# A change to a kernel

A Trainium2 kernel in raw Bass. Each change is traced through the code before it is run; then its result is given, and at the end why.

## The inputs

From the reference program:

~~~python
kernel_name = 'mk_xattn_ffn_d1_seqx_r4_c53b2c'
~~~

The reference program's inputs, by name, type and shape:

~~~text
x: float32 [4, 512, 512]
ctx_512: float32 [4, 512, 128]
L0_xattn_Wq: float32 [128, 128]
L0_xattn_Wk: float32 [128, 128]
L0_xattn_gamma_raw: float32 []
L0_ffn_w_gate: float32 [2048, 512]
L0_ffn_w_up: float32 [2048, 512]
L0_ffn_w_down: float32 [512, 2048]
~~~

## The kernel

This version passes the check below. Parts that the changes do not touch are left out, as marked.

~~~python
from contextlib import ExitStack
import concourse.bass as bass
from concourse import mybir
P = 128
F32 = mybir.dt.float32
BF16 = mybir.dt.bfloat16
I32 = mybir.dt.int32
I8 = mybir.dt.int8
ALU = mybir.AluOpType
ACT = mybir.ActivationFunctionType
AX = mybir.AxisListType
RMAX = bass.bass_isa.ReduceOp.max
MAGIC = 12582912.0
BIG = 3.0e38
HEADS, TOP_K_RATIO = 4, 0.3
LN_EPS, RMS_EPS, Q_EPS = 1e-5, 1e-6, 1e-5
def build(nc, x, ctx_h, Wq, Wk, gamma_raw, w_gate, w_up, w_down, out):
    B, N, D = x.shape
    DM = ctx_h.shape[2]
    F = w_gate.shape[0]
    NT = N // P
    KD = D // P
    NU = F // 512
    KF = F // P
    TILES = B * NT
    GROUP = 2048
    K_TOP = max(1, int(N * TOP_K_RATIO))
    SIM_SCALE = 1.0 / (float(DM // HEADS) ** 0.5 * HEADS)
    AIM = K_TOP - 4.5
    START_Z = 0.525
    STEPS = (1 / 170, 1 / 250, 1 / 250, 1 / 500)
    LAST_STEP = 24
    LEAD = 9
    BISECTIONS = 300
    assert NT == 4 and DM == P and NU == 4 and N == D == 512
    with ExitStack() as stack:
        def sb(name, shape, dt=F32):
            return stack.enter_context(nc.sbuf_tensor(name, shape, dt))
        def ps(name, shape, dt=F32):
            return stack.enter_context(nc.psum_tensor(name, shape, dt))
        def sem(name):
            return stack.enter_context(nc.semaphore(name))
        X = sb("X", [P, B, NT, D])
        C = sb("C", [P, B, NT, DM])
# ... lines 45 to 50 left out
        M = sb("M", [P, DM])
# ... lines 52 to 67 left out
        junk_a = S1[:, 3 * F + 1024:4 * F].bitcast(I8).rearrange("p (a f) -> p a f", a=4)
        hT = sb("hT", [P, N])
        GT = sb("GT", [P, N])
        sim = sb("sim", [P, NT, N])
        xc = sb("xc", [P, NT, N])
        sig_a = sb("sig_a", [P, NT, N])
        sig_b = wq_b[:, :, :].rearrange("p a f -> p (a f)").bitcast(F32).rearrange("p (t n) -> p t n", t=NT)
        SIG = [sig_a, sig_a, sig_b, sig_a]
        mask = sb("mask", [P, N])
        below = sb("below", [P, N])
        junk_s = sb("junk_s", [P, NT, N], I8)
        qx = sb("qx", [P, NT, D], BF16)
# ... lines 80 to 82 left out
        bns = sb("bns", [P, NT, 6])
# ... lines 84 to 86 left out
        sd, nthr, thr_t, cs, c_fin, idx, thr, ptmp = (srch[:, k, :] for k in range(8))
# ... lines 88 to 93 left out
        sumx, nmean, ssx, amx, var_x, rr, m_x, dx, inv_x, qsx, su_x = (xs[:, k, :] for k in range(11))
# ... lines 95 to 103 left out
        G = [ps(f"G{k}", [P, 512]) for k in range(2)]
        U = [ps(f"U{k}", [P, 512]) for k in range(2)]
        DN = ps("DN", [P, 512])
        AT = ps("AT", [P, 512])
        SIM = ps("SIM", [P, 512])
        TR = ps("TR", [P, 512])
        TRB = [TR, AT]
# ... lines 111 to 138 left out
        cnt_act = sem("cnt_act")
        miss_ready = sem("miss_ready")
        flag_ready = sem("flag_ready")
        a_ready = sem("a_ready")
# ... lines 143 to 146 left out
        ssx_ready = sem("ssx_ready")
# ... lines 148 to 152 left out
        qx_ready = sem("qx_ready")
# ... lines 154 to 167 left out
        W_ORDER = [(0, 2, 1, 3), (2, 3, 0, 1), (0, 1, 2, 3)]
        STAGE = [S0, S1, S0]
        block = stack.enter_context(nc.Block())
        def attention_slot(attn, slot):
            for a in range(1, B):
                k = slot + LEAD - NU * NT * (a - 1)
                if 0 <= k <= LAST_STEP:
                    attn(a, k)
        @block.sync
        def _(sp):
# ... lines 178 to 203 left out
            def xq(a):
                for j in range(NT):
                    sp.wait_ge(qx_ready, NT * a + j + 1)
                    if a:
                        sp.wait_ge(u_psum, NU * (NT * (a - 1) + j + 1))
                    sp.dma_start_transpose(xqT[:, j], qx[:, j, :]).then_inc(xqT_ready[j], 16)
            def store(i):
                sp.wait_ge(final_done, i + 1)
                b, t = divmod(i, NT)
                sp.dma_start(out[b, t * P:(t + 1) * P, :], X[:, b, t, :]).then_inc(s_out, 16)
# ... lines 214 to 230 left out
        def _(pe):
            def pre(a):
                if a >= 2:
                    pe.wait_ge(x1_ready, NT * (a - 1))
                for j in range(NT):
                    last = nc.tensor.transpose(AT[:, j * P:(j + 1) * P], C[:, a, j, :], identf[:, :])
                last.then_inc(ctxT_psum, 1)
            def pre_g(a):
                pe.wait_ge(hT_ready, a + 1)
                nc.tensor.matmul(AT[:, :], M[:, :], hT[:, :], start=True, stop=True).then_inc(gt_psum, 1)
            def sims(a, js):
                for j in js:
                    if j == 0:
                        pe.wait_ge(GT_ready, a + 1)
                    if NT * a + j:
                        pe.wait_ge(sim_ready, NT * a + j)
                    nc.tensor.matmul(SIM[:, :], GT[:, j * P:(j + 1) * P], hT[:, :],
                                     start=True, stop=True).then_inc(sim_psum, 1)
            def a_transposes(a, js):
                pe.wait_ge(a_ready, NT * a + NT)
                for j in js:
                    if j == 1 and a + 1 < B:
                        pe.wait_ge(GT_ready, a + 2)
                    if NT * a + j >= 2:
                        pe.wait_ge(x1_ready, NT * a + j - 1)
                    for s in range(NT):
                        last = nc.tensor.transpose(TRB[j % 2][:, s * P:(s + 1) * P], SIG[a][:, s, j * P:(j + 1) * P],
                                                   identf[:, :])
                    last.then_inc(aT_psum, 1)
            def attn_mid(a, k):
                if k in (1, 2):
                    sims(a, (2 * k - 1,))
            def attn(a, k):
                if k in (0, 1):
                    sims(a, (2 * k,))
                elif k == 9 and a + 1 < B:
                    pre(a + 1)
                elif k == 11 and a + 1 < B:
                    pre_g(a + 1)
                elif k in (18, 19):
                    a_transposes(a, (2 * k - 36, 2 * k - 35))
            def gate_up(i, n):
                b, t = divmod(i, NT)
                u = NU * i + n
                if n == 0:
                    pe.wait_ge(xqT_ready[t], 16 * (b + 1))
                if u >= 2:
                    pe.wait_ge(silu_done, u - 1)
                for k in range(KD):
                    last = nc.tensor.matmul(G[u % 2][:, :], xqT[:, t, k, :], WgT[:, 4 * n:4 * n + 4, k, :],
                                            start=(k == 0), stop=(k == KD - 1))
                last.then_inc(g_psum, 1)
                attention_slot(attn_mid, u)
                if u >= 2:
                    pe.wait_ge(mul_done, u - 1)
                for k in range(KD):
                    last = nc.tensor.matmul(U[u % 2][:, :], xqT[:, t, k, :], WuT[:, 4 * n:4 * n + 4, k, :],
                                            start=(k == 0), stop=(k == KD - 1))
                last.then_inc(u_psum, 1)
            def down(i):
                pe.wait_ge(hqT_ready[i % 2], 16 * (i // 2 + 1))
                if i:
                    pe.wait_ge(final_done, i)
                for k in range(KF):
                    last = nc.tensor.matmul(DN[:, :], hqT[:, i % 2, k, :], WdT[:, k, :],
                                            start=(k == 0), stop=(k == KF - 1))
                last.then_inc(down_psum, 1)
            pe.wait_ge(s_small, 48)
            pe.wait_ge(s_const, 5)
            nc.tensor.matmul(TR[:, 0:DM], wqk[:, 0, :], wqk[:, 1, :], start=True, stop=True).then_inc(s_m, 1)
            pe.wait_ge(s_ctx, 16)
            pre(0)
# ... lines 303 to 305 left out
            def w_total(w):
                pe.wait_ge(s_wabs, 4 * (w + 1))
                if w:
                    pe.wait_ge(s_wscale, w)
                nc.tensor.matmul(DN[:, 0:4], onesf[:, :], wsum[:, w, :], start=True, stop=True).then_inc(s_wtot, 1)
            w_total(0)
            w_total(1)
            attn(0, 9)
            attn(0, 11)
            attn(0, 18)
            attn(0, 19)
            sims(1, range(NT))
            w_total(2)
            pe.wait_ge(s_wtg[0], 16 * 4)
            pe.wait_ge(s_wtg[1], 16 * 4)
            for i in range(TILES):
                for n in range(NU):
                    gate_up(i, n)
                    if n == 1 and i >= 2:
                        if i == 2:
                            pe.wait_ge(s_wtg[0], 16 * 6)
                            pe.wait_ge(s_wtg[1], 16 * 6)
# ... lines 328 to 332 left out
        def _(act):
            A = nc.scalar.activation
            def evac_hT(a):
                act.wait_ge(ctxT_psum, a + 1)
                A(hT[:, :], AT[:, :], ACT.Copy).then_inc(hT_ready, 1)
            def evac_GT(a):
                act.wait_ge(gt_psum, a + 1)
                A(GT[:, :], AT[:, :], ACT.Copy).then_inc(GT_ready, 1)
            def sims(a, js):
                for j in js:
                    act.wait_ge(sim_psum, NT * a + j + 1)
                    if a:
                        act.wait_ge(a_ready, NT * (a - 1) + j + 1)
                    if j == 0 and a in (1, 3):
                        act.wait_ge(aT_psum, NT * min(a, 2))
                        act.wait_ge(w_ready, NT * min(a, 2))
                    if j == 0 and a == 2:
                        act.wait_ge(s_wtg[0], 16 * 6)
                        act.wait_ge(s_wtg[1], 16 * 6)
                    A(sim[:, j, :], SIM[:, :], ACT.Copy)
                    A(SIG[a][:, j, :], SIM[:, :], ACT.Tanh, scale=0.5).then_inc(sim_ready, 1)
            def counts(a, r):
                act.wait_ge(thr_act, 4 * a + r + 1)
                if (a, r) in ((1, 0), (2, 1), (3, 1)):
                    act.wait_ge(ssx_ready, NT * a)
                for j in range(NT):
                    A(junk_s[:, j, :], sim[:, j, :], ACT.Sign, bias=nthr[:, j:j + 1],
                      accum_out=cs[:, j:j + 1]).then_inc(cnt_act, 1)
            def x_squares(a):
                if 1 <= a < B - 1:
                    act.wait_ge(cnt_act, NT * (4 * (a + 1) + 1))
                for j in range(NT):
                    act.wait_ge(xc_ready, NT * a + j + 1)
                    A(junk_s[:, j, :], xc[:, j, :], ACT.Square, accum_out=ssx[:, j:j + 1]).then_inc(ssx_ready, 1)
            def attn_first(a, k):
                if k in (1, 2):
                    sims(a, (2 * k - 2,))
                elif k == 10 and a + 1 < B:
                    evac_hT(a + 1)
                elif k == 12 and a + 1 < B:
                    evac_GT(a + 1)
            def attn(a, k):
                if k in (1, 2):
                    sims(a, (2 * k - 1,))
                elif k in (4, 6, 8, 10):
                    counts(a, (k - 4) // 2)
                elif k == 21:
                    x_squares(a)
            def silu(i, n):
                b, t = divmod(i, NT)
                u = NU * i + n
                act.wait_ge(g_psum, u + 1)
                if n == 0:
                    act.wait_ge(xcoef, b + 1)
                if u >= 2:
                    act.wait_ge(mul_done, u - 1)
                A(sg[:, u % 2, :], G[u % 2][:, :], ACT.Silu, scale=gsc[:, b % 2, t:t + 1]).then_inc(silu_done, 1)
            def squares(i, half):
                act.wait_ge(mul_done, NU * i + 2 * half + 2)
                if i >= 4 and half == 0:
                    act.wait_ge(hcoef, i - 3)
                A(junk_a[:, 2 * (i % 2) + half, :], h[:, i % 2, half * 1024:(half + 1) * 1024], ACT.Square,
                  accum_out=ssh[:, i % 4, half:half + 1]).then_inc(ssh_ready, 1)
            def scale_h(i):
                act.wait_ge(hcoef, i + 1)
                if i:
                    act.wait_ge(hq_ready, i)
                A(yh, h[:, i % 2, :], ACT.Identity, bias=halfc[:, 3:4],
                  scale=qh[:, i % 4:i % 4 + 1]).then_inc(yh_ready, 1)
            def w_abs(w, groups):
                for g in groups:
                    act.wait_ge(s_win[w][g], 16)
                    A(junk_w[:, g, :], STAGE[w][:, g * GROUP:(g + 1) * GROUP], ACT.Abs,
                      accum_out=wsum[:, w, g:g + 1]).then_inc(s_wabs, 1)
            def w_scale(w, groups):
                act.wait_ge(s_wscale, w + 1)
                for g in groups:
                    seg = STAGE[w][:, g * GROUP:(g + 1) * GROUP]
                    A(seg, seg, ACT.Identity, bias=halfc[:, 3:4], scale=ws[:, w:w + 1]).then_inc(s_wy_act, 1)
            act.wait_ge(s_small, 48)
            A(gam[:, 1:2], gam[:, 0:1], ACT.Tanh, scale=0.5).then_inc(s_gam, 1)
            act.wait_ge(s_m, 1)
            A(M[:, :], TR[:, 0:DM], ACT.Copy, scale=SIM_SCALE).then_inc(s_msb, 1)
            evac_hT(0)
            evac_GT(0)
            sims(0, range(NT))
            act.wait_ge(s_const, 5)
            counts(0, 0)
            w_abs(0, (0, 1))
# ... lines 422 to 428 left out
            w_scale(1, (0, 1))
            evac_hT(1)
            evac_GT(1)
            w_abs(2, (0, 1))
            sims(1, range(NT))
            x_squares(0)
            w_abs(2, (2, 3))
            counts(1, 0)
            counts(1, 1)
            counts(1, 2)
            for i in range(TILES):
                for n in range(NU):
                    attention_slot(attn_first, NU * i + n)
                    silu(i, n)
# ... lines 443 to 452 left out
        def _(dve):
            V = nc.vector
            def sim_stats(a, js):
                for j in js:
                    dve.wait_ge(sim_ready, NT * a + j + 1)
                    V.bn_stats(bns[:, j, :], sim[:, j, :])
                dve.drain()
                for j in js:
                    last = V.bn_aggr(mvs[:, j, :], bns[:, j, :])
                last.then_inc(simstat, 1)
            def x_stats(a, js):
                if js[0] == 0:
                    dve.wait_ge(s_xin[a], 16)
                for j in js:
                    V.bn_stats(bnx[:, j, :], X[:, a, j, :])
                dve.drain()
                for j in js:
                    last = V.bn_aggr(mvx[:, j, :], bnx[:, j, :])
                last.then_inc(xstat, 1)
            chain = [0]
            def mark(ins):
                ins.then_inc(dve_step, 1)
                chain[0] += 1
                return chain[0]
            def rank_count(j, t_col):
                return mark(V.tensor_scalar(mask[:, :], sim[:, j, :], t_col, None, ALU.is_ge, ALU.add,
                                            accum_out=c_fin[:, j:j + 1]))
            def rank_below(j):
                return mark(V.scalar_tensor_tensor(below[:, :], mask[:, :], -BIG, sim[:, j, :], ALU.mult, ALU.add))
            def rank_max(j):
                return mark(V.max(m8[:, j, :], below[:, :]))
            def rank(a, j, between):
                if j == 0:
                    dve.wait_ge(thr_dve, a + 1)
                n = rank_count(j, thr_t[:, j:j + 1])
                between()
                dve.wait_ge(dve_step, n)
                n = rank_below(j)
                dve.wait_ge(dve_step, n)
                rank_max(j)
            def note_misses(a):
                V.tensor_scalar(idx, c_fin, AIM, None, ALU.subtract)
                dve.drain()
                V.tensor_reduce(miss[:, 0:1], idx, AX.X, ALU.max, apply_absolute_value=True)
                dve.drain()
                V.tensor_scalar(miss[:, 1:2], miss[:, 0:1], 4.0, None, ALU.is_gt).then_inc(miss_ready, 1)
            def threshold(a):
                V.tensor_scalar(idx, c_fin, -1.0, float(K_TOP - 1), ALU.mult, ALU.add)
# ... lines 501 to 509 left out
            def masked(a, js):
                for j in js:
                    dve.wait_ge(sig_ready, NT * a + j + 1)
                    V.scalar_tensor_tensor(SIG[a][:, j, :], sim[:, j, :], thr[:, j:j + 1], SIG[a][:, j, :],
                                           ALU.is_ge, ALU.mult).then_inc(a_ready, 1)
            def x1(a, js):
                for j in js:
                    dve.wait_ge(w_ready, NT * a + j + 1)
                    dve.wait_ge(aT_psum, NT * a + j + 1)
                    V.scalar_tensor_tensor(X[:, a, j, :], TRB[j % 2][:, :], 1.0, X[:, a, j, :], ALU.mult, ALU.add,
                                           accum_out=sumx[:, j:j + 1]).then_inc(x1_ready, 1)
            def x_absmax(a, js):
                for j in js:
                    dve.wait_ge(xc_ready, NT * a + j + 1)
                    V.tensor_reduce(amx[:, j:j + 1], xc[:, j, :], AX.X, ALU.max, apply_absolute_value=True)
                dve.drain()
            def x_coef(a):
                dve.wait_ge(rr_ready, a + 1)
                V.tensor_tensor(m_x, rr, amx, ALU.mult)
                dve.drain()
                V.tensor_scalar(dx, m_x, Q_EPS, 1.0 / 127.0, ALU.max, ALU.mult)
                dve.drain()
                V.reciprocal(inv_x, dx)
                dve.drain()
                V.tensor_tensor(qsx, rr, inv_x, ALU.mult).then_inc(qsx_ready, 1)
                V.tensor_scalar(gsc[:, a % 2, :], dx, wm[:, 0:1], None, ALU.mult)
                V.tensor_scalar(usc[:, a % 2, :], dx, wm[:, 1:2], None, ALU.mult)
                dve.drain()
                V.scalar_tensor_tensor(su2[:, a % 2, :], usc[:, a % 2, :], 1.0 / F, usc[:, a % 2, :],
                                       ALU.mult, ALU.mult).then_inc(xcoef, 1)
            def attn(a, k, between=None):
                if k in (2, 3):
                    sim_stats(a, (2 * k - 4, 2 * k - 3))
                elif k in (5, 6):
                    x_stats(a, (2 * k - 10, 2 * k - 9))
                elif k in (11, 12, 13, 14):
                    rank(a, k - 11, between or (lambda: None))
                    if k == 14:
                        dve.drain()
                        note_misses(a)
                elif k == 16:
                    general_path(a)
                    threshold(a)
                    masked(a, (0, 1))
                elif k == 17:
                    masked(a, (2, 3))
                elif k in (19, 20):
                    x1(a, (2 * k - 38, 2 * k - 37))
                elif k in (21, 22):
                    x_absmax(a, (2 * k - 42, 2 * k - 41))
                elif k == 23:
                    x_coef(a)
            def general_path(a):
                dve.wait_ge(flag_ready, a + 1)
                missed = dve.value_load(flag[0:1, 0:1].bitcast(I32))
                lo, hi, mid, c, up, dl, dr = (brk[:, k:k + 1] for k in range(7))
                with dve.If(missed != 0):
                    for j in range(NT):
                        V.tensor_reduce(lo, sim[:, j, :], AX.X, ALU.min)
                        V.tensor_reduce(hi, sim[:, j, :], AX.X, ALU.max)
                        V.tensor_reduce(dl, sim[:, j, :], AX.X, ALU.max, apply_absolute_value=True)
                        dve.drain()
                        V.tensor_scalar(dl, dl, 1e-6, 1e-37, ALU.mult, ALU.add)
                        dve.drain()
                        V.tensor_tensor(hi, dl, hi, ALU.add)
                        dve.drain()
                        with dve.Fori(0, BISECTIONS):
                            V.tensor_scalar(dl, lo, 0.5, None, ALU.mult)
                            dve.drain()
                            V.scalar_tensor_tensor(mid, hi, 0.5, dl, ALU.mult, ALU.add)
                            dve.drain()
                            V.tensor_scalar(mask[:, :], sim[:, j, :], mid, None, ALU.is_ge, ALU.add, accum_out=c)
                            dve.drain()
                            V.tensor_scalar(up, c, float(K_TOP), None, ALU.is_ge)
                            V.tensor_scalar(dr, c, float(K_TOP), None, ALU.is_lt)
                            dve.drain()
                            V.copy_predicated(lo, up.bitcast(I32), mid)
                            V.copy_predicated(hi, dr.bitcast(I32), mid)
                            dve.drain()
                        V.tensor_scalar(mask[:, :], sim[:, j, :], hi, None, ALU.is_ge, ALU.add,
                                        accum_out=c_fin[:, j:j + 1])
                        dve.drain()
                        V.scalar_tensor_tensor(below[:, :], mask[:, :], -BIG, sim[:, j, :], ALU.mult, ALU.add)
                        dve.drain()
                        V.max(m8[:, j, :], below[:, :])
                        dve.drain()
            def mul(i, n):
                u = NU * i + n
                dve.wait_ge(silu_done, u + 1)
                dve.wait_ge(u_psum, u + 1)
                if n == 0 and i >= 2:
                    dve.wait_ge(yh_ready, i - 1)
                V.tensor_tensor(h[:, i % 2, n * 512:(n + 1) * 512], U[u % 2][:, :], sg[:, u % 2, :],
                                ALU.mult).then_inc(mul_done, 1)
            def h_absmax(i, n):
                dve.wait_ge(mul_done, NU * i + n + 1)
                V.tensor_reduce(am4[:, i % 4, n:n + 1], h[:, i % 2, n * 512:(n + 1) * 512], AX.X, ALU.max,
                                apply_absolute_value=True)
                if n == NU - 1:
                    dve.drain()
                    V.tensor_reduce(amh[:, i % 4:i % 4 + 1], am4[:, i % 4, :], AX.X, ALU.max).then_inc(amh_ready, 1)
            def final(i):
                b, t = divmod(i, NT)
                dve.wait_ge(down_psum, i + 1)
                dve.wait_ge(hcoef, i + 1)
                V.scalar_tensor_tensor(X[:, b, t, :], DN[:, :], dh[:, i % 4:i % 4 + 1], X[:, b, t, :],
                                       ALU.mult, ALU.add).then_inc(final_done, 1)
            def w_scale(w):
                dve.wait_ge(s_wtot, w + 1)
                V.tensor_reduce(wm[:, w:w + 1], DN[:, 0:4], AX.X, ALU.add)
                dve.drain()
                V.tensor_scalar(wm[:, w:w + 1], wm[:, w:w + 1], 1.0 / (F * D), Q_EPS, ALU.mult, ALU.max)
                dve.drain()
                V.reciprocal(ws[:, w:w + 1], wm[:, w:w + 1]).then_inc(s_wscale, 1)
            w_done = [0]
            def w_abs(w, groups):
                for g in groups:
                    dve.wait_ge(s_win[w][g], 16)
                    V.tensor_reduce(wsum[:, w, g:g + 1], STAGE[w][:, g * GROUP:(g + 1) * GROUP], AX.X, ALU.add,
                                    apply_absolute_value=True).then_inc(s_wabs, 1)
            def w_quant(w, groups):
                for g in groups:
                    n = w_done[0]
                    w_done[0] += 1
                    if w < 2 and g < 2:
                        dve.wait_ge(s_wy_act, 2 * w + g + 1)
                    else:
                        dve.wait_ge(s_wy_pool, (2 * w + g - 1) if w < 2 else (4 + g + 1))
                    if n >= 2:
                        dve.wait_ge(s_wtg[n % 2], 16 * (n // 2))
                    V.tensor_scalar(wq_b[:, n % 2, :], STAGE[w][:, g * GROUP:(g + 1) * GROUP], -MAGIC, 1.0,
                                    ALU.add, ALU.min)
                    dve.drain()
                    V.tensor_scalar(wq_b[:, n % 2, :], wq_b[:, n % 2, :], -1.0, None, ALU.max).then_inc(s_wq, 1)
            attn(0, 2)
            attn(0, 3)
            attn(0, 5)
            attn(0, 6)
            w_abs(0, (2, 3))
            w_scale(0)
            w_quant(0, (0, 2, 1, 3))
            w_abs(1, (2, 3))
            for k in (11, 12, 13):
                attn(0, k)
            w_scale(1)
            attn(0, 14)
            w_quant(1, (2,))
            attn(0, 16)
            attn(0, 17)
            w_quant(1, (3, 0))
            attn(0, 19)
            attn(0, 20)
            w_quant(1, (1,))
            attn(0, 21)
            attn(0, 22)
            attn(0, 23)
            w_scale(2)
            for k in (2, 3, 5, 6):
                attn(1, k)
            for i in range(TILES):
                for n in range(NU):
                    u = NU * i + n
                    mul(i, n)
                    before = (lambda: h_absmax((u - 1) // NU, (u - 1) % NU)) if u else (lambda: None)
                    ranked = any(11 <= u + LEAD - NU * NT * (a - 1) < 15 for a in range(1, B))
                    if not ranked:
                        before()
                    if n == 2 and i >= 2:
                        final(i - 2)
                    attention_slot(lambda a, k: attn(a, k, before), u)
                    if u < 4:
                        w_quant(2, (u,))
# ... lines 682 to 685 left out
        def _(pool):
            G_ = nc.gpsimd
            rsq, root, recip = halfc[:, 0:1], halfc[:, 1:2], halfc[:, 2:3]
            def bc(col, n):
                return col.to_broadcast([P, n])
# ... lines 691 to 702 left out
            pool.drain()
            def sigmoids(a, js):
                for j in js:
                    pool.wait_ge(sim_ready, NT * a + j + 1)
                    G_.tensor_scalar(SIG[a][:, j, :], SIG[a][:, j, :], gam[:, 2:3], gam[:, 2:3],
                                     ALU.mult, ALU.add).then_inc(sig_ready, 1)
            def first_threshold(a):
                pool.wait_ge(simstat, 2 * a + 2)
                G_.tensor_tensor(sd, mvs[:, :, 1], bc(root, NT), ALU.pow)
                pool.drain()
                G_.tensor_scalar(ptmp, sd, -START_Z, 0.0, ALU.mult, ALU.add)
                pool.drain()
                G_.tensor_tensor(nthr, ptmp, mvs[:, :, 0], ALU.subtract).then_inc(thr_act, 1)
            def update(a, r):
                pool.wait_ge(cnt_act, NT * (4 * a + r) + NT)
                g = STEPS[r] / 2
                G_.tensor_scalar(ptmp, cs, N - 2 * AIM, g, ALU.add, ALU.mult)
                pool.drain()
                G_.tensor_tensor(ptmp, ptmp, sd, ALU.mult)
                pool.drain()
                last = G_.tensor_tensor(nthr, nthr, ptmp, ALU.subtract)
                if r < 3:
                    last.then_inc(thr_act, 1)
                else:
                    pool.drain()
                    G_.tensor_scalar(thr_t, nthr, -1.0, 0.0, ALU.mult, ALU.add).then_inc(thr_dve, 1)
            def ln_coef(a):
                pool.wait_ge(xstat, 2 * a + 2)
                G_.tensor_scalar(lnc[:, 3, :], mvx[:, :, 1], LN_EPS, 1.0, ALU.add, ALU.mult)
                pool.drain()
                G_.tensor_tensor(lnc[:, 0, :], lnc[:, 3, :], bc(rsq, NT), ALU.pow)
                pool.drain()
                G_.tensor_scalar(lnc[:, 3, :], lnc[:, 0, :], gam[:, 3:4], 0.0, ALU.mult, ALU.add)
                pool.drain()
                G_.tensor_scalar(lnc[:, 1, :], lnc[:, 3, :], 1.0, 1.0, ALU.mult, ALU.add)
                G_.tensor_tensor(lnc[:, 2, :], lnc[:, 3, :], mvx[:, :, 0], ALU.mult)
                pool.drain()
                G_.tensor_scalar(lnc[:, 2, :], lnc[:, 2, :], -1.0, 0.0, ALU.mult, ALU.add)
                pool.drain()
            def lnx(a, js):
                for j in js:
                    G_.tensor_scalar(X[:, a, j, :], X[:, a, j, :], lnc[:, 1, j:j + 1], lnc[:, 2, j:j + 1],
                                     ALU.mult, ALU.add)
            def add_a(a, js):
                pool.drain()
                for j in js:
                    pool.wait_ge(a_ready, NT * a + j + 1)
                    G_.tensor_tensor(X[:, a, j, :], X[:, a, j, :], SIG[a][:, j, :], ALU.add).then_inc(w_ready, 1)
            def centre(a, js):
                for j in js:
                    pool.wait_ge(x1_ready, NT * a + j + 1)
                    G_.tensor_scalar(nmean[:, j:j + 1], sumx[:, j:j + 1], -1.0 / D, 0.0, ALU.mult, ALU.add)
                    pool.drain()
                    G_.tensor_scalar(xc[:, j, :], X[:, a, j, :], nmean[:, j:j + 1], 1.0,
                                     ALU.add, ALU.mult).then_inc(xc_ready, 1)
            def x_rr(a):
                pool.wait_ge(ssx_ready, NT * a + NT)
                G_.tensor_scalar(var_x, ssx, (1.0 + RMS_EPS) / D, LN_EPS * RMS_EPS, ALU.mult, ALU.add)
                pool.drain()
                G_.tensor_tensor(rr, var_x, bc(rsq, NT), ALU.pow).then_inc(rr_ready, 1)
            def x_round(a, js):
                pool.wait_ge(qsx_ready, a + 1)
                for j in js:
                    G_.tensor_scalar(xc[:, j, :], xc[:, j, :], qsx[:, j:j + 1], MAGIC, ALU.mult, ALU.add)
                    pool.drain()
                    if a:
                        pool.wait_ge(xqT_ready[j], 16 * a)
                    G_.tensor_scalar(qx[:, j, :], xc[:, j, :], -MAGIC, 1.0, ALU.add, ALU.mult).then_inc(qx_ready, 1)
            def any_miss(a):
                pool.wait_ge(miss_ready, a + 1)
                G_.partition_all_reduce(flag[:, 0:1], miss[:, 1:2], P, RMAX).then_inc(flag_ready, 1)
            def attn(a, k):
                if k == 2:
                    sigmoids(a, (0, 1))
                elif k == 3:
                    sigmoids(a, (2, 3))
                    first_threshold(a)
                elif k in (4, 6, 8, 10):
                    update(a, (k - 4) // 2)
                elif k == 7:
                    ln_coef(a)
                elif k in (9, 11):
                    lnx(a, (k - 9, k - 8))
                elif k == 14:
                    any_miss(a)
                elif k in (16, 17):
                    add_a(a, (2 * k - 32, 2 * k - 31))
                elif k in (19, 20):
                    centre(a, (2 * k - 38, 2 * k - 37))
                elif k == 22:
                    x_rr(a)
                elif k in (23, 24):
                    x_round(a, (2 * k - 46, 2 * k - 45))
            def h_coef(i):
                b, t = divmod(i, NT)
                c = i % 4
                su, su2f = usc[:, b % 2, t:t + 1], su2[:, b % 2, t:t + 1]
                v0, v1, r, sr, m, inv = (hsc[:, n:n + 1] for n in range(6))
                if t == 0:
                    pool.wait_ge(xcoef, b + 1)
                pool.wait_ge(ssh_ready, 2 * i + 2)
                G_.tensor_scalar(v0, ssh[:, c, 0:1], su2f, RMS_EPS, ALU.mult, ALU.add)
                pool.drain()
                G_.tensor_scalar(v1, ssh[:, c, 1:2], su2f, v0, ALU.mult, ALU.add)
                pool.drain()
                G_.tensor_tensor(r, v1, rsq, ALU.pow)
                pool.drain()
                G_.tensor_tensor(sr, r, su, ALU.mult)
                pool.drain()
                pool.wait_ge(amh_ready, i + 1)
                G_.tensor_scalar(m, amh[:, c:c + 1], sr, Q_EPS, ALU.mult, ALU.max)
                pool.drain()
                G_.tensor_tensor(inv, m, recip, ALU.pow)
                if i >= 4:
                    pool.wait_ge(final_done, i - 3)
                G_.tensor_scalar(dh[:, c:c + 1], m, 1.0 / 127.0, wm[:, 2:3], ALU.mult, ALU.mult)
                pool.drain()
                G_.tensor_scalar(qh[:, c:c + 1], inv, sr, 127.0, ALU.mult, ALU.mult).then_inc(hcoef, 1)
            def h_round(i):
                pool.wait_ge(yh_ready, i + 1)
                if i >= 2:
                    pool.wait_ge(hqT_ready[i % 2], 16 * (i // 2))
                G_.tensor_scalar(hq[:, i % 2, :], yh, -MAGIC, 1.0, ALU.add, ALU.mult).then_inc(hq_ready, 1)
            def w_scale(w, groups):
                pool.wait_ge(s_wscale, w + 1)
                for g in groups:
                    seg = STAGE[w][:, g * GROUP:(g + 1) * GROUP]
                    G_.tensor_scalar(seg, seg, ws[:, w:w + 1], MAGIC, ALU.mult, ALU.add).then_inc(s_wy_pool, 1)
            attn(0, 2)
            attn(0, 3)
            attn(0, 4)
            w_scale(0, (2,))
            attn(0, 6)
            w_scale(0, (3,))
            attn(0, 7)
            attn(0, 8)
            attn(0, 9)
            attn(0, 10)
            attn(0, 11)
            w_scale(1, (2,))
            attn(0, 14)
            w_scale(1, (3,))
            for k in (16, 17, 19, 20, 22, 23, 24):
                attn(0, k)
            attn(1, 2)
            attn(1, 3)
            attn(1, 4)
            w_scale(2, (0, 1))
            attn(1, 6)
            w_scale(2, (2, 3))
            attn(1, 7)
            attn(1, 8)
            for i in range(TILES):
                for n in range(NU):
                    if n == 1 and i:
                        h_coef(i - 1)
                    if n == 3 and i:
# ... lines 860 to 865 left out
_INS = ["x", "ctx_512", "L0_xattn_Wq", "L0_xattn_Wk", "L0_xattn_gamma_raw", "L0_ffn_w_gate", "L0_ffn_w_up",
        "L0_ffn_w_down"]
def kernel(**inputs):
# ... lines 869 to 874 left out
    for name in _INS:
# ... lines 876 to 879 left out
        args.append(nc.dram_tensor(f"in_{name}", a.shape, _mybir.dt.from_np(a.dtype), kind="ExternalInput").ap())
    shape = arrays["in_x"].shape
    args.append(nc.dram_tensor("out_0", shape, _mybir.dt.float32, kind="ExternalOutput").ap())
# ... lines 883 to 886 left out
~~~

## The check

Each version is built for the chip and then run in the instruction-level simulator with its race detector on. The run must end, and the outputs must be finite and agree with the reference within bounds. A version can fail by a data race, a semaphore race, a deadlock, NaN or inf, wrong values, a read of memory that it has not written, or a refusal by the build. The simulator fills memory that was never written with NaN and refuses most reads of bytes that still belong to an earlier tile. The race detector takes semaphore waits and drains, with what follows from them, as order. Queue order serves between TensorE's matmuls and transposes, except in the row-tile case below; on another engine it does not order a compute instruction's write after an earlier compute instruction's read, whatever the distance. It also counts as data races, when nothing orders them, two engines on one PSUM bank and 32-partition quadrant, reads included; two matmuls from different row tiles of one tiling mode into one bank and quadrant; and two Pool instructions in which different Q7 cores both read or both write the same 16 partitions, the cores being counted from each operand's start partition. A wait on an engine's compute instruction covers its earlier compute instructions. Most reads of SBUF or PSUM bytes last written under another tensor's name are refused, padding included.

## Change 1, to the kernel above

~~~diff
--- before.py
+++ after.py
@@ -29,8 +29,8 @@
     AIM = K_TOP - 4.5
     START_Z = 0.525
     STEPS = (1 / 170, 1 / 250, 1 / 250, 1 / 500)
-    LAST_STEP = 24
-    LEAD = 9
+    LAST_STEP = 23
+    LEAD = 10
     BISECTIONS = 300
     assert NT == 4 and DM == P and NU == 4 and N == D == 512
     with ExitStack() as stack:
@@ -68,8 +68,7 @@
         junk_a = S1[:, 3 * F + 1024:4 * F].bitcast(I8).rearrange("p (a f) -> p a f", a=4)
         hT = sb("hT", [P, N])
         GT = sb("GT", [P, N])
-        sim = sb("sim", [P, NT, N])
-        xc = sb("xc", [P, NT, N])
+        ROWS = [sb(f"rows{k}", [P, NT, N]) for k in range(2)]
         sig_a = sb("sig_a", [P, NT, N])
         sig_b = wq_b[:, :, :].rearrange("p a f -> p (a f)").bitcast(F32).rearrange("p (t n) -> p t n", t=NT)
         SIG = [sig_a, sig_a, sig_b, sig_a]
@@ -258,17 +257,17 @@
                                                    identf[:, :])
                     last.then_inc(aT_psum, 1)
             def attn_mid(a, k):
-                if k in (1, 2):
-                    sims(a, (2 * k - 1,))
+                if k == 20:
+                    a_transposes(a, (2, 3))
             def attn(a, k):
-                if k in (0, 1):
-                    sims(a, (2 * k,))
+                if k < 4:
+                    sims(a, (k,))
+                elif k == 7 and a + 1 < B:
+                    pre(a + 1)
                 elif k == 9 and a + 1 < B:
-                    pre(a + 1)
-                elif k == 11 and a + 1 < B:
                     pre_g(a + 1)
-                elif k in (18, 19):
-                    a_transposes(a, (2 * k - 36, 2 * k - 35))
+                elif k == 18:
+                    a_transposes(a, (0, 1))
             def gate_up(i, n):
                 b, t = divmod(i, NT)
                 u = NU * i + n
@@ -310,10 +309,9 @@
                 nc.tensor.matmul(DN[:, 0:4], onesf[:, :], wsum[:, w, :], start=True, stop=True).then_inc(s_wtot, 1)
             w_total(0)
             w_total(1)
-            attn(0, 9)
-            attn(0, 11)
-            attn(0, 18)
-            attn(0, 19)
+            pre(1)
+            pre_g(1)
+            a_transposes(0, range(NT))
             sims(1, range(NT))
             w_total(2)
             pe.wait_ge(s_wtg[0], 16 * 4)
@@ -321,7 +319,7 @@
             for i in range(TILES):
                 for n in range(NU):
                     gate_up(i, n)
-                    if n == 1 and i >= 2:
+                    if n == 2 and i >= 2:
                         if i == 2:
                             pe.wait_ge(s_wtg[0], 16 * 6)
                             pe.wait_ge(s_wtg[1], 16 * 6)
@@ -341,43 +339,39 @@
             def sims(a, js):
                 for j in js:
                     act.wait_ge(sim_psum, NT * a + j + 1)
-                    if a:
-                        act.wait_ge(a_ready, NT * (a - 1) + j + 1)
+                    if a >= 2:
+                        act.wait_ge(qx_ready, NT * (a - 1))
                     if j == 0 and a in (1, 3):
                         act.wait_ge(aT_psum, NT * min(a, 2))
                         act.wait_ge(w_ready, NT * min(a, 2))
                     if j == 0 and a == 2:
                         act.wait_ge(s_wtg[0], 16 * 6)
                         act.wait_ge(s_wtg[1], 16 * 6)
-                    A(sim[:, j, :], SIM[:, :], ACT.Copy)
+                    A(ROWS[a % 2][:, j, :], SIM[:, :], ACT.Copy)
                     A(SIG[a][:, j, :], SIM[:, :], ACT.Tanh, scale=0.5).then_inc(sim_ready, 1)
             def counts(a, r):
                 act.wait_ge(thr_act, 4 * a + r + 1)
-                if (a, r) in ((1, 0), (2, 1), (3, 1)):
+                if a and r == 0:
                     act.wait_ge(ssx_ready, NT * a)
                 for j in range(NT):
-                    A(junk_s[:, j, :], sim[:, j, :], ACT.Sign, bias=nthr[:, j:j + 1],
+                    A(junk_s[:, j, :], ROWS[a % 2][:, j, :], ACT.Sign, bias=nthr[:, j:j + 1],
                       accum_out=cs[:, j:j + 1]).then_inc(cnt_act, 1)
-            def x_squares(a):
-                if 1 <= a < B - 1:
-                    act.wait_ge(cnt_act, NT * (4 * (a + 1) + 1))
-                for j in range(NT):
+            def x_squares(a, js):
+                for j in js:
                     act.wait_ge(xc_ready, NT * a + j + 1)
-                    A(junk_s[:, j, :], xc[:, j, :], ACT.Square, accum_out=ssx[:, j:j + 1]).then_inc(ssx_ready, 1)
+                    A(junk_s[:, j, :], ROWS[a % 2][:, j, :], ACT.Square, accum_out=ssx[:, j:j + 1]).then_inc(ssx_ready, 1)
             def attn_first(a, k):
-                if k in (1, 2):
-                    sims(a, (2 * k - 2,))
+                if 1 <= k <= 4:
+                    sims(a, (k - 1,))
+                elif k == 8 and a + 1 < B:
+                    evac_hT(a + 1)
                 elif k == 10 and a + 1 < B:
-                    evac_hT(a + 1)
-                elif k == 12 and a + 1 < B:
                     evac_GT(a + 1)
             def attn(a, k):
-                if k in (1, 2):
-                    sims(a, (2 * k - 1,))
-                elif k in (4, 6, 8, 10):
-                    counts(a, (k - 4) // 2)
-                elif k == 21:
-                    x_squares(a)
+                if k in (5, 7, 9, 11):
+                    counts(a, (k - 5) // 2)
+                elif k in (20, 21):
+                    x_squares(a, (2 * k - 40, 2 * k - 39))
             def silu(i, n):
                 b, t = divmod(i, NT)
                 u = NU * i + n
@@ -431,7 +425,7 @@
             evac_GT(1)
             w_abs(2, (0, 1))
             sims(1, range(NT))
-            x_squares(0)
+            x_squares(0, range(NT))
             w_abs(2, (2, 3))
             counts(1, 0)
             counts(1, 1)
@@ -455,7 +449,7 @@
             def sim_stats(a, js):
                 for j in js:
                     dve.wait_ge(sim_ready, NT * a + j + 1)
-                    V.bn_stats(bns[:, j, :], sim[:, j, :])
+                    V.bn_stats(bns[:, j, :], ROWS[a % 2][:, j, :])
                 dve.drain()
                 for j in js:
                     last = V.bn_aggr(mvs[:, j, :], bns[:, j, :])
@@ -474,20 +468,20 @@
                 ins.then_inc(dve_step, 1)
                 chain[0] += 1
                 return chain[0]
-            def rank_count(j, t_col):
-                return mark(V.tensor_scalar(mask[:, :], sim[:, j, :], t_col, None, ALU.is_ge, ALU.add,
+            def rank_count(a, j, t_col):
+                return mark(V.tensor_scalar(mask[:, :], ROWS[a % 2][:, j, :], t_col, None, ALU.is_ge, ALU.add,
                                             accum_out=c_fin[:, j:j + 1]))
-            def rank_below(j):
-                return mark(V.scalar_tensor_tensor(below[:, :], mask[:, :], -BIG, sim[:, j, :], ALU.mult, ALU.add))
+            def rank_below(a, j):
+                return mark(V.scalar_tensor_tensor(below[:, :], mask[:, :], -BIG, ROWS[a % 2][:, j, :], ALU.mult, ALU.add))
             def rank_max(j):
                 return mark(V.max(m8[:, j, :], below[:, :]))
             def rank(a, j, between):
                 if j == 0:
                     dve.wait_ge(thr_dve, a + 1)
-                n = rank_count(j, thr_t[:, j:j + 1])
+                n = rank_count(a, j, thr_t[:, j:j + 1])
                 between()
                 dve.wait_ge(dve_step, n)
-                n = rank_below(j)
+                n = rank_below(a, j)
                 dve.wait_ge(dve_step, n)
                 rank_max(j)
             def note_misses(a):
@@ -510,7 +504,7 @@
             def masked(a, js):
                 for j in js:
                     dve.wait_ge(sig_ready, NT * a + j + 1)
-                    V.scalar_tensor_tensor(SIG[a][:, j, :], sim[:, j, :], thr[:, j:j + 1], SIG[a][:, j, :],
+                    V.scalar_tensor_tensor(SIG[a][:, j, :], ROWS[a % 2][:, j, :], thr[:, j:j + 1], SIG[a][:, j, :],
                                            ALU.is_ge, ALU.mult).then_inc(a_ready, 1)
             def x1(a, js):
                 for j in js:
@@ -521,7 +515,7 @@
             def x_absmax(a, js):
                 for j in js:
                     dve.wait_ge(xc_ready, NT * a + j + 1)
-                    V.tensor_reduce(amx[:, j:j + 1], xc[:, j, :], AX.X, ALU.max, apply_absolute_value=True)
+                    V.tensor_reduce(amx[:, j:j + 1], ROWS[a % 2][:, j, :], AX.X, ALU.max, apply_absolute_value=True)
                 dve.drain()
             def x_coef(a):
                 dve.wait_ge(rr_ready, a + 1)
@@ -538,13 +532,13 @@
                 V.scalar_tensor_tensor(su2[:, a % 2, :], usc[:, a % 2, :], 1.0 / F, usc[:, a % 2, :],
                                        ALU.mult, ALU.mult).then_inc(xcoef, 1)
             def attn(a, k, between=None):
-                if k in (2, 3):
-                    sim_stats(a, (2 * k - 4, 2 * k - 3))
-                elif k in (5, 6):
-                    x_stats(a, (2 * k - 10, 2 * k - 9))
-                elif k in (11, 12, 13, 14):
-                    rank(a, k - 11, between or (lambda: None))
-                    if k == 14:
+                if k in (3, 4):
+                    sim_stats(a, (2 * k - 6, 2 * k - 5))
+                elif k in (8, 9):
+                    x_stats(a, (2 * k - 16, 2 * k - 15))
+                elif k in (12, 13, 14, 15):
+                    rank(a, k - 12, between or (lambda: None))
+                    if k == 15:
                         dve.drain()
                         note_misses(a)
                 elif k == 16:
@@ -555,9 +549,9 @@
                     masked(a, (2, 3))
                 elif k in (19, 20):
                     x1(a, (2 * k - 38, 2 * k - 37))
-                elif k in (21, 22):
-                    x_absmax(a, (2 * k - 42, 2 * k - 41))
-                elif k == 23:
+                elif k == 21:
+                    x_absmax(a, range(NT))
+                elif k == 22:
                     x_coef(a)
             def general_path(a):
                 dve.wait_ge(flag_ready, a + 1)
@@ -565,9 +559,9 @@
                 lo, hi, mid, c, up, dl, dr = (brk[:, k:k + 1] for k in range(7))
                 with dve.If(missed != 0):
                     for j in range(NT):
-                        V.tensor_reduce(lo, sim[:, j, :], AX.X, ALU.min)
-                        V.tensor_reduce(hi, sim[:, j, :], AX.X, ALU.max)
-                        V.tensor_reduce(dl, sim[:, j, :], AX.X, ALU.max, apply_absolute_value=True)
+                        V.tensor_reduce(lo, ROWS[a % 2][:, j, :], AX.X, ALU.min)
+                        V.tensor_reduce(hi, ROWS[a % 2][:, j, :], AX.X, ALU.max)
+                        V.tensor_reduce(dl, ROWS[a % 2][:, j, :], AX.X, ALU.max, apply_absolute_value=True)
                         dve.drain()
                         V.tensor_scalar(dl, dl, 1e-6, 1e-37, ALU.mult, ALU.add)
                         dve.drain()
@@ -578,7 +572,7 @@
                             dve.drain()
                             V.scalar_tensor_tensor(mid, hi, 0.5, dl, ALU.mult, ALU.add)
                             dve.drain()
-                            V.tensor_scalar(mask[:, :], sim[:, j, :], mid, None, ALU.is_ge, ALU.add, accum_out=c)
+                            V.tensor_scalar(mask[:, :], ROWS[a % 2][:, j, :], mid, None, ALU.is_ge, ALU.add, accum_out=c)
                             dve.drain()
                             V.tensor_scalar(up, c, float(K_TOP), None, ALU.is_ge)
                             V.tensor_scalar(dr, c, float(K_TOP), None, ALU.is_lt)
@@ -586,10 +580,10 @@
                             V.copy_predicated(lo, up.bitcast(I32), mid)
                             V.copy_predicated(hi, dr.bitcast(I32), mid)
                             dve.drain()
-                        V.tensor_scalar(mask[:, :], sim[:, j, :], hi, None, ALU.is_ge, ALU.add,
+                        V.tensor_scalar(mask[:, :], ROWS[a % 2][:, j, :], hi, None, ALU.is_ge, ALU.add,
                                         accum_out=c_fin[:, j:j + 1])
                         dve.drain()
-                        V.scalar_tensor_tensor(below[:, :], mask[:, :], -BIG, sim[:, j, :], ALU.mult, ALU.add)
+                        V.scalar_tensor_tensor(below[:, :], mask[:, :], -BIG, ROWS[a % 2][:, j, :], ALU.mult, ALU.add)
                         dve.drain()
                         V.max(m8[:, j, :], below[:, :])
                         dve.drain()
@@ -641,18 +635,18 @@
                                     ALU.add, ALU.min)
                     dve.drain()
                     V.tensor_scalar(wq_b[:, n % 2, :], wq_b[:, n % 2, :], -1.0, None, ALU.max).then_inc(s_wq, 1)
-            attn(0, 2)
             attn(0, 3)
-            attn(0, 5)
-            attn(0, 6)
+            attn(0, 4)
+            attn(0, 8)
+            attn(0, 9)
             w_abs(0, (2, 3))
             w_scale(0)
             w_quant(0, (0, 2, 1, 3))
             w_abs(1, (2, 3))
-            for k in (11, 12, 13):
+            for k in (12, 13, 14):
                 attn(0, k)
             w_scale(1)
-            attn(0, 14)
+            attn(0, 15)
             w_quant(1, (2,))
             attn(0, 16)
             attn(0, 17)
@@ -661,20 +655,21 @@
             attn(0, 20)
             w_quant(1, (1,))
             attn(0, 21)
+            attn(1, 3)
+            attn(1, 4)
             attn(0, 22)
-            attn(0, 23)
             w_scale(2)
-            for k in (2, 3, 5, 6):
-                attn(1, k)
+            attn(1, 8)
+            attn(1, 9)
             for i in range(TILES):
                 for n in range(NU):
                     u = NU * i + n
                     mul(i, n)
                     before = (lambda: h_absmax((u - 1) // NU, (u - 1) % NU)) if u else (lambda: None)
-                    ranked = any(11 <= u + LEAD - NU * NT * (a - 1) < 15 for a in range(1, B))
+                    ranked = any(12 <= u + LEAD - NU * NT * (a - 1) < 16 for a in range(1, B))
                     if not ranked:
                         before()
-                    if n == 2 and i >= 2:
+                    if n == 3 and i >= 2:
                         final(i - 2)
                     attention_slot(lambda a, k: attn(a, k, before), u)
                     if u < 4:
@@ -753,7 +748,7 @@
                     pool.wait_ge(x1_ready, NT * a + j + 1)
                     G_.tensor_scalar(nmean[:, j:j + 1], sumx[:, j:j + 1], -1.0 / D, 0.0, ALU.mult, ALU.add)
                     pool.drain()
-                    G_.tensor_scalar(xc[:, j, :], X[:, a, j, :], nmean[:, j:j + 1], 1.0,
+                    G_.tensor_scalar(ROWS[a % 2][:, j, :], X[:, a, j, :], nmean[:, j:j + 1], 1.0,
                                      ALU.add, ALU.mult).then_inc(xc_ready, 1)
             def x_rr(a):
                 pool.wait_ge(ssx_ready, NT * a + NT)
@@ -763,36 +758,35 @@
             def x_round(a, js):
                 pool.wait_ge(qsx_ready, a + 1)
                 for j in js:
-                    G_.tensor_scalar(xc[:, j, :], xc[:, j, :], qsx[:, j:j + 1], MAGIC, ALU.mult, ALU.add)
+                    G_.tensor_scalar(ROWS[a % 2][:, j, :], ROWS[a % 2][:, j, :], qsx[:, j:j + 1], MAGIC, ALU.mult, ALU.add)
                     pool.drain()
                     if a:
                         pool.wait_ge(xqT_ready[j], 16 * a)
-                    G_.tensor_scalar(qx[:, j, :], xc[:, j, :], -MAGIC, 1.0, ALU.add, ALU.mult).then_inc(qx_ready, 1)
+                    G_.tensor_scalar(qx[:, j, :], ROWS[a % 2][:, j, :], -MAGIC, 1.0, ALU.add, ALU.mult).then_inc(qx_ready, 1)
             def any_miss(a):
                 pool.wait_ge(miss_ready, a + 1)
                 G_.partition_all_reduce(flag[:, 0:1], miss[:, 1:2], P, RMAX).then_inc(flag_ready, 1)
             def attn(a, k):
-                if k == 2:
-                    sigmoids(a, (0, 1))
-                elif k == 3:
-                    sigmoids(a, (2, 3))
+                if k == 4:
                     first_threshold(a)
-                elif k in (4, 6, 8, 10):
-                    update(a, (k - 4) // 2)
-                elif k == 7:
+                elif k in (5, 7, 9, 11):
+                    update(a, (k - 5) // 2)
+                elif k in (6, 8):
+                    sigmoids(a, (k - 6, k - 5))
+                elif k == 10:
                     ln_coef(a)
-                elif k in (9, 11):
-                    lnx(a, (k - 9, k - 8))
-                elif k == 14:
+                elif k in (12, 14):
+                    lnx(a, (k - 12, k - 11))
+                elif k == 15:
                     any_miss(a)
                 elif k in (16, 17):
                     add_a(a, (2 * k - 32, 2 * k - 31))
                 elif k in (19, 20):
                     centre(a, (2 * k - 38, 2 * k - 37))
-                elif k == 22:
+                elif k == 21:
                     x_rr(a)
-                elif k in (23, 24):
-                    x_round(a, (2 * k - 46, 2 * k - 45))
+                elif k in (22, 23):
+                    x_round(a, (2 * k - 44, 2 * k - 43))
             def h_coef(i):
                 b, t = divmod(i, NT)
                 c = i % 4
@@ -828,30 +822,33 @@
                 for g in groups:
                     seg = STAGE[w][:, g * GROUP:(g + 1) * GROUP]
                     G_.tensor_scalar(seg, seg, ws[:, w:w + 1], MAGIC, ALU.mult, ALU.add).then_inc(s_wy_pool, 1)
-            attn(0, 2)
-            attn(0, 3)
             attn(0, 4)
+            attn(0, 6)
+            attn(0, 5)
             w_scale(0, (2,))
-            attn(0, 6)
+            attn(0, 7)
             w_scale(0, (3,))
-            attn(0, 7)
+            attn(0, 9)
             attn(0, 8)
-            attn(0, 9)
             attn(0, 10)
+            attn(0, 12)
             attn(0, 11)
+            attn(0, 14)
             w_scale(1, (2,))
-            attn(0, 14)
+            attn(0, 15)
             w_scale(1, (3,))
-            for k in (16, 17, 19, 20, 22, 23, 24):
+            for k in (16, 17, 19, 20, 21):
                 attn(0, k)
-            attn(1, 2)
-            attn(1, 3)
             attn(1, 4)
+            attn(0, 22)
+            attn(0, 23)
+            attn(1, 5)
+            attn(1, 6)
             w_scale(2, (0, 1))
-            attn(1, 6)
+            attn(1, 7)
             w_scale(2, (2, 3))
-            attn(1, 7)
             attn(1, 8)
+            attn(1, 9)
             for i in range(TILES):
                 for n in range(NU):
                     if n == 1 and i:
~~~

### Trace

1. The hunks, in diff order.
 - Constants: `LAST_STEP` 24 to 23, `LEAD` 9 to 10.
 - Buffers: `sim` and `xc` become `ROWS[0]` and `ROWS[1]`, both [P, NT, N] fp32, picked by `a % 2`.
 - PE: `sims` at k 0..3, `pre(a+1)` at k 7, `pre_g(a+1)` at k 9, `a_transposes` at k 18 and in `attn_mid` at k 20. The prologue has `pre(1)`, `pre_g(1)`, `a_transposes(0, ...)`. The n test before the left-out lines moves from 1 to 2.
 - ACT: `sims` waits `qx_ready` for a >= 2 in place of `a_ready`; the `counts` guard changes; `x_squares` is split over k 20 and 21 and loses its `cnt_act` wait; `evac_hT(a+1)` at k 8, `evac_GT(a+1)` at k 10.
 - DVE: sim stats k 3, 4; x stats 8, 9; rank 12..15; absmax 21; coef 22. The prologue is reordered; `final` moves to n 3.
 - Pool: step numbers shift, and the prologue is reordered.

2. Space. Two tensors of 4*512*4 = 8192 bytes per partition replace two of the same size, so nothing grows. New operands are SBUF fp32, as before.

3. `ROWS[0]` for a=0. Can `centre(0)` overwrite similarity rows still in use? It writes after `pool.wait_ge(x1_ready, NT * a + j + 1)`. The x1 instruction follows rank, masked and stats on DVE, and a wait on it covers those. ACT's reads in `counts(0, 0..3)` are covered because Pool's `update(0, 3)` waited `cnt_act` 16. PE does not read the rows. Closed.

4. `ROWS[1]` for a=1. The first writer is ACT `sims(1)`, with no earlier user. The `a_ready` wait is dropped, but `SIG[1]` is `sig_a`, also used by a=0. For a=1, j=0, `aT_psum` >= 4 and `w_ready` >= 4 remain; `add_a(0)` waited for `a_ready` up to 4 before raising `w_ready`. That closes the reuse of `sig_a`.

5. `ROWS[0]` for a=2. ACT waits `qx_ready` >= 4. The four `x_round(0)` writes of `qx` are Pool's last reads. DVE's absmax of a=0 precedes `qsx_ready`, which Pool waited for. ACT's squares precede `ssx_ready` 4, which Pool's `x_rr(0)` waited for. Closed.

6. Prologue, Pool. `attn(0, 4)` is `first_threshold(0)`, then sigmoids 0, 1, then update 0, update 1, update 2, sigmoids 2, 3, `ln_coef(0)`, lnx, update 3, lnx, `any_miss`. Each update r waits `cnt_act` 4r + 4 with `thr_act` r + 1 already raised. `ln_coef` waits `xstat` 2, raised by DVE `attn(0, 8)` and `attn(0, 9)`. `attn(1, 4)` overwrites `nthr` after `cnt_act` 16, so a=0's counts are past. No cycle here.

7. Prologue, DVE. After `attn(0, 21)` it runs `attn(1, 3)`, which needs `sim_ready` 5 and 6. ACT's `sims(1)` needs `aT_psum` 4 (PE `a_transposes(0, range(NT))`, the last of which needs `x1_ready` 2) and `w_ready` 4. All come from earlier work. `attn(0, 22)` needs `rr_ready` 1, from Pool `x_rr(0)`, which needs `ssx_ready` 4 from ACT `x_squares(0)`, placed after `sims(1)`. No cycle.

8. Loop entry. `attention_slot` computes `k = slot + LEAD - NU * NT * (a - 1)`. With LEAD 10, a=1 has k = 10 at slot 0 and k = 23 at slot 13. a=2 has k = slot - 6: k = 0 at slot 6, 7 at slot 13, 9 at slot 15. a=3 has k = slot - 22. Steps of a=1 with k below 10 can only come from the prologues.
 - DVE's prologue holds 3, 4, 8, 9 for a=1: complete.
 - Pool's holds 4 to 9: complete.
 - ACT's has `sims(1)` and counts 0, 1, 2, which are k 5, 7, 9. The k 8 step for a=1 is `evac_hT(2)`.
 - PE's has `sims(1)`. The k 7 and k 9 steps for a=1 are `pre(2)` and `pre_g(2)`.

9. Who issues `pre(2)`, `pre_g(2)` and `evac_hT(2)`? In the passing code they sat at k 9, 11 and 10, reached at slots 0, 2 and 1 with LEAD 9. Now k 7 needs slot -3, k 9 slot -1 and k 8 slot -2, which `range(TILES)` never gives. The changed PE prologue prints `pre(1)`, `pre_g(1)`, `a_transposes(0, range(NT))`, `sims(1, range(NT))`, `w_total(2)`, then the loop; none has argument 2. ACT's printed end is `evac_hT(1)`, `evac_GT(1)`, `w_abs`, `sims(1)`, `x_squares(0)`, `w_abs`, three counts, then the loop. Left-out prologue lines are unchanged and served code in which these calls came from the loop.

10. The consumer at slot 0. ACT runs `attention_slot(attn_first, NU * i + n)` before `silu(i, n)`. With a=1, k=10: `elif k == 10 and a + 1 < B: evac_GT(a + 1)`. `x` is [4, 512, 512], so B is 4 and 2 < B. `evac_GT(2)` waits `act.wait_ge(gt_psum, a + 1)`, that is `gt_psum` >= 3. Its only printed increment is in `pre_g`. `pre_g(0)` belongs to the left-out start and `pre_g(1)` is printed: total 2.

11. Could a later `pre_g` raise it to 3? The next is `pre_g(3)`, from a=2 at k=9, slot 15. PE runs `gate_up(0, 0)` and `gate_up(0, 1)`. At u=2 `pe.wait_ge(silu_done, u - 1)` needs `silu_done` 1. ACT raises that in `silu(0, 0)`, which stands behind `evac_GT(2)` on its own queue. So PE stops at u=2 and never reaches slot 15. DVE stops at `mul(0, 0)` on `silu_done` 1. Pool may go on a little but cannot raise `gt_psum`. The wait is never met, on every schedule.

12. The remaining places: had ACT passed, PE's `sims(2)` would have needed `GT_ready` 3 over a context never transposed. The moved `final` at n 3 and the `down` gate only matter after the stop. Lines 328 to 332, `threshold` and `w_transposes` are left out and do not enter the count above.

13. Forecast. The row sharing is ordered in steps 3 to 5, and the prologues have no cycle in the printed lines. The raised LEAD skips a=1's steps 7 and 9 on PE and 8 on ACT, while step 10 on ACT still waits for their result. ACT should block at slot 0 with `gt_psum` at 2 against 3, and PE and DVE behind it. A hang is expected, certain rather than schedule dependent.

Verdict before the run: it deadlocks (chance of passing: 3 in 100).

### Result

The version deadlocked.

~~~text
DeadlockException: Deadlock detected!
simulate(): machine quiescent with 39 timeline(s) still parked — deadlock:
  core 0 I-104: parked on SemWait { wait: SyncWait { sync_type: semaphore, id: 125, ant_name: Some("s_wq"), wait_mode: sem_ge_imm, wait_value: Some(9), wait_reg: None }, receive_overhead_ns: 0 }
  core 0 I-1439: parked on SemWait { wait: SyncWait { sync_type: semaphore, id: 134, ant_name: Some("gt_psum"), wait_mode: sem_ge_imm, wait_value: Some(3), wait_reg: None }, receive_overhead_ns: 8 }
  core 0 I-2215: parked on SemWait { wait: SyncWait { sync_type: semaphore, id: 164, ant_name: Some("silu_done"), wait_mode: sem_ge_imm, wait_value: Some(1), wait_reg: None }, receive_overhead_ns: 11 }
  core 0 I-314: parked on SemWait { wait: SyncWait { sync_type: semaphore, id: 164, ant_name: Some("silu_done"), wait_mode: sem_ge_imm, wait_value: Some(1), wait_reg: None }, receive_overhead_ns: 29 }
[cut]
~~~

## Trying a fix

Step 9 found the calls that nobody issues, and steps 10 and 11 the stop. I-1439 is ACT's `evac_GT(2)`, parked on `gt_psum` at 3 against two increments. The two `silu_done` waits at 1 follow from it on PE and DVE. The list is cut after four entries.

~~~diff
--- before.py
+++ after.py
@@ -314,5 +314,7 @@
             a_transposes(0, range(NT))
             sims(1, range(NT))
+            pre(2)
             w_total(2)
+            pre_g(2)
             pe.wait_ge(s_wtg[0], 16 * 4)
             pe.wait_ge(s_wtg[1], 16 * 4)
@@ -428,4 +430,5 @@
             x_squares(0, range(NT))
             w_abs(2, (2, 3))
+            evac_hT(2)
             counts(1, 0)
             counts(1, 1)
~~~

`pre(2)` follows the last reads of `hT` and `GT` in `sims(1)` and waits `x1_ready` 4, so `AT` is free. `evac_hT(2)` precedes the counts, and `w_total(2)` precedes `pre_g(2)`, so neither closes a cycle through Pool's `w_scale(2)`. `gt_psum` then reaches 3. The main risk is later: ACT's `sims(2)` now waits `s_wtg` 96 at slot 7 instead of 8, and the order of the sync queue is left out. A pass is likely. Chance of passing: 84 in 100.

The patched version passed the check.

The pass confirms that the three added calls supply what ACT awaits at slot 0; the patched version was not run on a chip. It cures the fault and keeps the shared rows and `LEAD = 10`. The kernel before the change issued these calls inside the loop; now PE waits for `evac_hT(2)` before `gate_up(0, 0)`. By the printed code `evac_hT(2)` could also stand after `counts(1, 2)`, since `w_total(2)` precedes `pre_g(2)`. The later wait for `s_wtg` was met.

## Why change 1 failed

The rule comes from the code: a wait cannot be met if its increment is never issued, or is issued only behind that wait. Before the change, `LEAD = 9` with steps 9, 10 and 11 put all three producers inside the loop and ahead of their consumer, at slots 0 to 2. A chip would hang as well; the Trainium skill's page on debugging hangs names unsatisfiable semaphore waits as a usual cause.

The trace in hindsight. The forecast was right. Steps 8 to 11 decided it: the slot arithmetic, the missing `pre(2)`, `pre_g(2)` and `evac_hT(2)`, and the count of increments.

In step 9 the words "none has argument 2" are too wide: the list holds `w_total(2)`, whose 2 is a weight index; what holds is that no `pre` or `pre_g` in it has 2. The step also took the left-out prologue lines as holding none of the three calls; the failing run bears that out for the awaited increment, and the repair agrees with it. The failing run stops too early to test all of the row sharing. The patched version keeps the shared rows and passes, which agrees with steps 3 to 5.

To carry over. When a lead constant and step numbers shift in a slot-driven pipeline, list for the first in-loop unit every step that falls before slot 0 on each engine, and check that each one whose result is awaited is issued, in a prologue or elsewhere, where that wait does not hold it back.
